# A change to a kernel

A Trainium2 kernel in Tile for eight cores. Each change is traced through the code before it is run; then its result is given, and at the end why.

## The inputs

From the reference program:

~~~python
kernel_name = 'mk_cond_resid_d2_seqx_r2_b13ec0'
~~~

The reference program's inputs, by name, type and shape, before any split over the cores:

~~~text
x: bfloat16 [8, 1024, 512]
cond_512: bfloat16 [8, 256]
L0_cond_weight: bfloat16 [512, 512]
L0_cond_bias: bfloat16 [512]
L0_cond_affine_w: bfloat16 [512, 256]
L0_cond_affine_b: bfloat16 [512]
L1_cond_k_aff_w: bfloat16 [512, 256]
L1_cond_k_aff_b: bfloat16 [512]
L1_cond_k_w: bfloat16 [512, 512]
L1_cond_k_b: bfloat16 [512]
L1_cond_o_aff_w: bfloat16 [512, 256]
L1_cond_o_aff_b: bfloat16 [512]
L1_cond_o_w: bfloat16 [512, 512]
L1_cond_o_b: bfloat16 [512]
~~~

## The kernel

This version passes the check below.

~~~python
import math
from contextlib import ExitStack
from concourse import mybir
from concourse.libnrt import PhysicalAddress, get_dma_mask_from_physical, logical_to_physical_core_id
from concourse.masks import make_identity
F32 = mybir.dt.float32
BF16 = mybir.dt.bfloat16
ACT = mybir.ActivationFunctionType
ALU = mybir.AluOpType
AX = mybir.AxisListType.X
P = 128
B, L, C, H, D = 8, 1024, 512, 16, 32
CT = C // P
CH = 512
NCH = L // CH
NS = 4
NG = 16
ALL = ("core_a", "core_b", "hbm")
SCALE = 1.0 / math.sqrt(D)
BIG = 30000.0
def input_shard_spec():
    return {"x": (ALL, None, None), "cond_512": (ALL, None)}
def kernel(tc, ins, outs):
    nc = tc.nc
    out = outs[0]
    x, cond = ins["x"], ins["cond_512"]
    Ws = [ins["L0_cond_weight"], ins["L1_cond_k_w"], ins["L1_cond_o_w"]]
    As = [ins["L0_cond_affine_w"], ins["L1_cond_k_aff_w"], ins["L1_cond_o_aff_w"]]
    vecs = [ins["L0_cond_affine_b"], ins["L0_cond_bias"], ins["L1_cond_k_aff_b"], ins["L1_cond_k_b"],
            ins["L1_cond_o_aff_b"]]
    o_b = ins["L1_cond_o_b"]
    with ExitStack() as st:
        const = st.enter_context(tc.tile_pool(name="const", bufs=1))
        work = st.enter_context(tc.tile_pool(name="work", bufs=2))
        rcv = st.enter_context(tc.tile_pool(name="rcv", bufs=1))
        psT = st.enter_context(tc.psum_pool(name="psT", bufs=2))
        psX = st.enter_context(tc.psum_pool(name="psX", bufs=3))
        pieces = [(0, 0, C), (1, 0, 256), (1, 256, 512)]
        oall = [const.tile([P, 4, o1 - o0], BF16, name=f"oall{n}_{o0}") for n, o0, o1 in pieces]
        with tc.manual_schedule():
            body(tc, nc, const, work, psT, psX, oall, x, cond, Ws, As, vecs, o_b)
        ev = [rcv.tile([P, B, 4, o1 - o0], BF16, name=f"ev{n}_{o0}") for n, o0, o1 in pieces]
        pid = nc.sync.partition_id()
        with tc.collective(replica_groups=[list(range(8))], shared_outs=[e[:] for e in ev], sems=len(pieces)) as cc:
            for arm in tc.SwitchCoreId([mybir.EngineType.Pool]):
                rank = arm.logical % 8
                first = arm.logical - rank
                phys = [logical_to_physical_core_id(first + r, arm.node_id_4, trn_type="TRN2") for r in range(8)]
                pa = PhysicalAddress.from_phys(phys[0])
                masks = [get_dma_mask_from_physical(ps, phys[0]) for ps in phys]
                total = sum(bin(m).count("1") for m in masks)
                for i, (n, o0, o1) in enumerate(pieces):
                    cc.remote_dma(ev[i][:, rank], oall[i][:], remote_sem=cc.sems[i], pid=pa.pnc,
                                  routing_id=pa.rid, dma_engine_mask=masks[rank])
                if rank == 0:
                    for i, (n, o0, o1) in enumerate(pieces):
                        cc.wait_inc(cc.sems[i], total, acquire=[ev[i][:]])
            with tc.If(pid == 0):
                for i, (n, o0, o1) in enumerate(pieces):
                    dst = out[:, CH * n:CH * n + CH, :].rearrange("b (p q) o -> p b q o", q=4)
                    if o1 - o0 == C:
                        for hb in range(2):
                            bs = slice(4 * hb, 4 * hb + 4)
                            nc.sync.dma_start(out=dst[:, bs].rearrange("p b q o -> p b (q o)"),
                                              in_=ev[i][:, bs].rearrange("p b q o -> p b (q o)"))
                    else:
                        for q in range(4):
                            nc.sync.dma_start(out=dst[:, :, q, o0:o1], in_=ev[i][:, :, q])
def body(tc, nc, const, work, psT, psX, oall, x, cond, Ws, As, vecs, o_b):
    def tile(shape, dt, name):
        return const.tile(shape, dt, name=name)
    aff = [const.tile([P, CT, 256], BF16, name="aff", bufs=2) for i in range(3)]
    Wn = [const.tile([P, CT, C], BF16, name="Wn", bufs=2) for i in range(3)]
    xs = tile([P, 2 * NCH, 2, C], BF16, "xs")
    wbc = tile([P, 256], BF16, "wbc")
    vrow = tile([20, P], BF16, "vrow")
    orow = tile([P, C], BF16, "orow")
    ident = tile([P, P], BF16, "ident")
    ones = tile([P, P], BF16, "ones")
    def ldw(eng, i):
        eng.dma_start(out=Wn[i][:], in_=Ws[i].rearrange("(t p) s -> p t s", p=P))
    def lda(eng, i):
        eng.dma_start(out=aff[i][:], in_=As[i].rearrange("(t p) s -> p t s", p=P))
    def ldv(eng, i):
        eng.dma_start(out=vrow[4 * i:4 * i + 4, :], in_=vecs[i].rearrange("(t p) -> t p", p=P))
    def ldx(eng, n):
        eng.dma_start(out=xs[:, 2 * n:2 * n + 2].rearrange("p a e c -> p a (e c)"),
                      in_=x[0, CH * n:CH * n + CH, :].rearrange("(a p e) c -> p a (e c)", p=P, e=2))
    mhalf = tile([P, CT], F32, "mhalf")
    nc.gpsimd.memset(mhalf[:], -0.5)
    nc.vector.memset(ones[:], 1.0)
    nc.vector.memset(orow[:], 0.0)
    make_identity(nc, ident[:])
    nc.sync.dma_start(out=wbc[:], in_=cond[0:1, :].to_broadcast([P, 256]))
    lda(nc.scalar, 0)
    ldv(nc.sync, 0)
    ldw(nc.scalar, 0)
    ldx(nc.sync, 0)
    ldv(nc.sync, 1)
    ldv(nc.sync, 2)
    ldv(nc.sync, 3)
    ldv(nc.sync, 4)
    lda(nc.sync, 1)
    ldw(nc.sync, 1)
    ldx(nc.sync, 1)
    lda(nc.sync, 2)
    ldw(nc.sync, 2)
    for c in range(4):
        nc.sync.dma_start(out=orow[32 * c:32 * c + 1, :], in_=o_b.rearrange("(a c) -> a c", a=1))
    i16 = tile([P, 16], BF16, "i16")
    blk = tile([P, 8], BF16, "blk")
    mP = tile([P, 4], F32, "mP")
    mL = tile([P, 4], F32, "mL")
    B16 = tile([P, P], BF16, "B16")
    E32 = tile([P, D], BF16, "E32")
    vcol = tile([P, 20], F32, "vcol")
    style = tile([P, 3, CT], F32, "style")
    s2 = tile([P, 3, CT], BF16, "s2")
    demod = tile([P, 3, CT], F32, "demod")
    WT = [tile([P, CT, C], BF16, f"WT{i}") for i in range(3)]
    Wo4 = tile([P, 4, CT, C], BF16, "Wo4")
    Zp = [tile([P, P, 48], BF16, f"Zp{i}") for i in range(NCH)]
    x1T = [tile([P, CT, CH], BF16, f"x1T{n}") for n in range(NCH)]
    gains = [1.0 / 16.0, 1.0, 1.0]
    vofs = [0, 8, 16]
    def do_style(i):
        for t in range(CT):
            junk = work.tile([P, 256], BF16, name="junk")
            nc.vector.tensor_tensor_reduce(
                out=junk[:], in0=aff[i][:, t, :], in1=wbc[:], op0=ALU.mult, op1=ALU.add,
                scale=gains[i], scalar=vcol[:, vofs[i] + t:vofs[i] + t + 1], accum_out=style[:, i, t:t + 1])
        nc.vector.tensor_mul(s2[:, i, :], style[:, i, :], style[:, i, :])
    def transposes(i):
        pt = psX.tile([P, CT, C], BF16, name="pX")
        for ct in range(CT):
            for ot in range(CT):
                nc.tensor.transpose(pt[:, ct, ot * P:(ot + 1) * P], Wn[i][:, ot, ct * P:(ct + 1) * P], ident[:])
        return pt
    def squares(i, pt):
        sq = work.tile([P, CT, C], BF16, name="sq", bufs=1)
        for ct in range(CT):
            nc.scalar.activation(sq[:, ct, :], pt[:, ct, :], ACT.Square)
        return sq
    def demods(i, sq):
        pd = psT.tile([P, CT], F32, name="pT")
        for ot in range(CT):
            for ct in range(CT):
                nc.tensor.matmul(pd[:, ot:ot + 1], lhsT=sq[:, ct, ot * P:(ot + 1) * P], rhs=s2[:, i, ct:ct + 1],
                                 start=ct == 0, stop=ct == CT - 1)
        tmp = work.tile([P, CT], F32, name="tmp")
        nc.vector.tensor_scalar(out=tmp[:], in0=pd[:], scalar1=1e-8, scalar2=None, op0=ALU.add)
        nc.gpsimd.tensor_tensor(out=demod[:, i, :], in0=tmp[:], in1=mhalf[:], op=ALU.pow)
    def styled(i, pt):
        for ct in range(CT):
            nc.vector.tensor_scalar(out=WT[i][:, ct, :], in0=pt[:, ct, :], scalar1=style[:, i, ct:ct + 1],
                                    scalar2=None, op0=ALU.mult)
    def scaled(i):
        dg = work.tile([P, CT, P], BF16, name="dg", bufs=1)
        for ot in range(CT):
            nc.vector.tensor_scalar(out=dg[:, ot, :], in0=ident[:], scalar1=demod[:, i, ot:ot + 1], scalar2=None,
                                    op0=ALU.mult)
        for ct in range(CT):
            pt = psT.tile([P, 512], F32, name="pT")
            for ot in range(CT):
                nc.tensor.matmul(pt[:, ot * P:(ot + 1) * P], lhsT=Wn[i][:, ot, ct * P:(ct + 1) * P],
                                 rhs=dg[:, ot, :], start=True, stop=True, skip_group_check=True)
            if ct % 2:
                nc.vector.tensor_scalar(out=WT[i][:, ct, :], in0=pt[:], scalar1=style[:, i, ct:ct + 1],
                                        scalar2=None, op0=ALU.mult)
            else:
                nc.scalar.activation(WT[i][:, ct, :], pt[:], ACT.Copy, scale=style[:, i, ct:ct + 1])
    def xpose(n):
        xT = work.tile([P, CT, CH], BF16, name="xT")
        for c in range(4):
            cc, ch = c // 2, c % 2
            pt = psT.tile([P, CT, P], BF16, name="pT")
            for ct in range(CT):
                nc.tensor.transpose(pt[:, ct, :], xs[:, 2 * n + ch, cc, ct * P:(ct + 1) * P], ident[:])
            nc.scalar.copy(out=xT[:, :, c * P:(c + 1) * P], in_=pt[:])
        return xT
    def l0(n, xT, ots):
        for ot in ots:
            ps = psT.tile([P, CH], F32, name="pT")
            y = work.tile([P, CH], BF16, name="y")
            for ct in range(CT):
                nc.tensor.matmul(ps[:], lhsT=WT[0][:, ct, ot * P:(ot + 1) * P], rhs=xT[:, ct, :],
                                 start=ct == 0, stop=ct == CT - 1)
            nc.scalar.activation(y[:], ps[:], ACT.Identity, bias=vcol[:, 4 + ot:5 + ot], scale=demod[:, 0, ot:ot + 1])
            nc.vector.tensor_scalar(out=y[:], in0=y[:], scalar1=-256.0, scalar2=256.0, op0=ALU.max, op1=ALU.min)
            nc.vector.tensor_add(x1T[n][:, ot, :], y[:], xT[:, ot, :])
    kTs = {}
    def kproj(n, ots):
        if n not in kTs:
            kTs[n] = work.tile([P, CT, CH], BF16, name="kT", bufs=1)
        kT = kTs[n]
        for ot in ots:
            ps = psT.tile([P, CH], F32, name="pT")
            for ct in range(CT):
                nc.tensor.matmul(ps[:], lhsT=WT[1][:, ct, ot * P:(ot + 1) * P], rhs=x1T[n][:, ct, :],
                                 start=ct == 0, stop=ct == CT - 1)
            nc.scalar.activation(kT[:, ot, :], ps[:], ACT.Identity, bias=vcol[:, 12 + ot:13 + ot],
                                 scale=demod[:, 1, ot:ot + 1])
    Lt = {}
    def select(n, rs):
        kT = kTs[n]
        for r in rs:
            sr = slice(32 * r, 32 * r + 32)
            ps = psT.tile([P, CT, P], F32, name="pT")
            for c in range(4):
                nc.tensor.matmul(ps[32 * c:32 * c + 32], lhsT=ident[sr, sr],
                                 rhs=kT[sr, :, P * c:P * c + P], start=True, stop=True, skip_group_check=True)
            zo = Zp[n][:, :, r:16:4].rearrange("p t i -> p i t")
            if r % 2:
                nc.vector.tensor_copy(out=zo, in_=ps[:])
            else:
                nc.scalar.copy(out=zo, in_=ps[:])
    def expand(n, s):
        Lt[n, s] = work.tile([P, 32, 4, 16], BF16, name="L", bufs=2)
        ts = slice(32 * s, 32 * s + 32)
        for c in range(4):
            nc.vector.tensor_scalar(out=Lt[n, s][:, :, c, :], in0=Zp[n][:, ts, 0:16], scalar1=mL[:, c:c + 1], scalar2=None,
                                    op0=ALU.mult)
    def scores(n, s):
        px = psX.tile([P, 2, 512], F32, name="pX")
        for g in range(NG):
            for e in range(2):
                t = 32 * s + 2 * g + e
                nc.tensor.matmul(px[64 * e:64 * e + 64, g // 8, 48 * (g % 8):48 * (g % 8) + 48],
                                 lhsT=Lt[n, s][:, t - 32 * s].rearrange("p c j -> p (c j)"), rhs=Zp[n][:, t, :],
                                 start=g % 8 == 0, stop=False, skip_group_check=True)
        sv = px[:, :, 0:384].rearrange("p k (g w) -> p k g w", w=48)
        nm = work.tile([P, 2, 8], BF16, name="nm", bufs=3)
        nc.vector.tensor_reduce(out=nm[:], in_=sv[:, :, :, 0:16], axis=AX, op=ALU.max, negate=True)
        dm = work.tile([P, NG, 16], BF16, name="dm", bufs=3)
        nc.vector.tensor_tensor(out=dm[:], in0=i16[:].unsqueeze(1).to_broadcast([P, NG, 16]),
                                in1=nm[:].rearrange("p k g -> p (k g)").unsqueeze(2).to_broadcast([P, NG, 16]),
                                op=ALU.mult)
        Vn = V[(NS * n + s) % 3]
        nc.scalar.copy(out=Vn[:, :, 0:32].rearrange("p (k g) d -> p k g d", k=2), in_=sv[:, :, :, 16:48])
        return px, sv, dm, Vn
    V = [tile([P, NG, 33], BF16, f"V{i}") for i in range(3)]
    def softmax(px, sv, dm, Vn):
        for k in range(2):
            nc.tensor.matmul(sv[:, k, :, 0:16], lhsT=B16[:], rhs=dm[:, 8 * k:8 * k + 8, :], start=False, stop=True,
                             skip_group_check=True)
        pe = work.tile([P, 2, 8, 16], BF16, name="pe", bufs=3)
        nc.scalar.activation(pe[:], sv[:, :, :, 0:16], ACT.Exp, scale=SCALE)
        pbd = work.tile([P, NG, 4, 16], BF16, name="pbd", bufs=3)
        for c in range(4):
            nc.vector.tensor_scalar(out=pbd[:, :, c, :], in0=pe[:].rearrange("p k g q -> p (k g) q"),
                                    scalar1=mP[:, c:c + 1], scalar2=None, op0=ALU.mult)
        return px, pbd, Vn
    aTs = {}
    def attn(n, s, px, pbd, Vn):
        if s == 0:
            aTs[n] = work.tile([P, H, P], BF16, name="aT")
        for g in range(NG):
            for e in range(2):
                es = slice(64 * e, 64 * e + 64)
                nc.tensor.matmul(px[es, g // 8, 33 * (g % 8):33 * (g % 8) + 33],
                                 lhsT=pbd[es, g].rearrange("p c q -> p (c q)"), rhs=Vn[es, g, :],
                                 start=True, stop=True, skip_group_check=True)
        av = px[:, :, 0:264].rearrange("p k (g d) -> p k g d", d=33)
        rd = work.tile([P, 2, 8], F32, name="rd")
        nc.vector.reciprocal(rd[:], av[:, :, :, 32])
        an = work.tile([P, 2, 8, D], BF16, name="an")
        nc.vector.tensor_tensor(out=an[:], in0=av[:, :, :, 0:32], in1=rd[:].unsqueeze(3).to_broadcast([P, 2, 8, D]),
                                op=ALU.mult)
        nc.vector.transpose(out=aTs[n][:].rearrange("p h (e u) -> p u e h", e=2)[:, 16 * s:16 * s + 16],
                            in_=an[:].rearrange("p k g d -> p (k g d)"))
    def ostart(n, o0, o1):
        w = o1 - o0
        pq = psX.tile([P, 2, 512], F32, name="pX")
        pt = [psT.tile([P, 512], F32, name="pT") for _ in range(2)]
        po = [pq[:, 0, 0:w], pq[:, 1, 0:w], pt[0][:, 0:w], pt[1][:, 0:w]]
        xv = x1T[n][:].rearrange("p f (a e u g) -> p f a g e u", a=2, e=2, g=2)
        for Q in range(4):
            g, cc = Q // 2, Q % 2
            for i, ft in enumerate(range(o0 // P, o1 // P)):
                nc.tensor.matmul(po[Q][:, i * P:(i + 1) * P], lhsT=xv[:, ft, cc, g], rhs=ident[:],
                                 start=i == 0, stop=False, skip_group_check=True)
        for Q in range(4):
            s = slice(32 * Q, 32 * Q + 32)
            nc.tensor.matmul(po[Q], lhsT=ones[s, :], rhs=orow[s, o0:o1], start=False, stop=False, skip_group_check=True)
        return po
    def oheads(n, po, o0, o1, hs):
        for h in hs:
            for Q in range(4):
                s = slice(32 * Q, 32 * Q + 32)
                nc.tensor.matmul(po[Q], lhsT=aTs[n][s, h, :], rhs=Wo4[s, h % 4, h // 4, o0:o1],
                                 start=False, stop=h == H - 1, skip_group_check=True)
    def oend(i, po):
        for Q in range(4):
            if Q % 2:
                nc.vector.tensor_copy(out=oall[i][:, Q], in_=po[Q])
            else:
                nc.scalar.copy(out=oall[i][:, Q], in_=po[Q])
    with nc.allow_low_precision("sums of one 1 and zeros"):
        nc.vector.tensor_reduce(out=i16[:], in_=ident[:].rearrange("p (a q) -> p q a", q=16), axis=AX, op=ALU.add)
        nc.vector.tensor_reduce(out=blk[:], in_=ident[:].rearrange("p (a q) -> p a q", q=16), axis=AX, op=ALU.add)
        nc.vector.tensor_reduce(out=E32[:], in_=ident[:].rearrange("p (a q) -> p q a", q=D), axis=AX, op=ALU.add)
    nc.vector.tensor_reduce(out=mP[:], in_=blk[:].rearrange("p (a t) -> p t a", t=4), axis=AX, op=ALU.add)
    nc.vector.tensor_reduce(out=mL[:], in_=blk[:].rearrange("p (a t) -> p a t", t=2), axis=AX, op=ALU.add)
    nc.vector.tensor_copy(out=B16[:].rearrange("p (a q) -> p a q", q=16), in_=blk[:].unsqueeze(2).to_broadcast([P, 8, 16]))
    for i in range(3):
        nc.gpsimd.memset(V[i][:, :, 32:33], 1.0)
    for n in range(NCH):
        nc.gpsimd.tensor_copy(out=Zp[n][:, :, 16:48], in_=E32[:].unsqueeze(1).to_broadcast([P, P, D]))
    pt0 = transposes(0)
    pv = psT.tile([P, 20], BF16, name="pT")
    nc.tensor.transpose(pv[:], vrow[:], ident[0:20, 0:20])
    nc.vector.tensor_copy(out=vcol[:], in_=pv[:])
    xTA = xpose(0)
    do_style(0)
    styled(0, pt0)
    sq0 = squares(0, pt0)
    demods(0, sq0)
    pt1 = transposes(1)
    do_style(1)
    l0(0, xTA, range(4))
    styled(1, pt1)
    sq1 = squares(1, pt1)
    demods(1, sq1)
    xTB = xpose(1)
    kproj(0, range(4))
    l0(1, xTB, range(2))
    select(0, range(4))
    expand(0, 0)
    expand(0, 1)
    do_style(2)
    pt2 = transposes(2)
    ex = [(n, s) for n in range(NCH) for s in range(NS)]
    sc, sm = {}, {}
    po = None
    for i in range(len(ex) + 1):
        if i == 4:
            select(1, range(4))
            expand(1, 0)
            expand(1, 1)
        if i < len(ex):
            sc[i] = scores(*ex[i])
        if i in (0, 1):
            expand(0, i + 2)
        if i in (4, 5):
            expand(1, i - 2)
        if i == 0:
            sq2 = squares(2, pt2)
            demods(2, sq2)
        if i == 1:
            scaled(2)
            for c in range(4):
                for r in range(4):
                    nc.sync.dma_start(out=Wo4[32 * c:32 * c + 32, r], in_=WT[2][32 * r:32 * r + 32])
        if i == 2:
            l0(1, xTB, range(2, 4))
        if i == 3:
            kproj(1, range(4))
        if i >= 1:
            attn(*ex[i - 1], *sm.pop(i - 1))
        if i == 5:
            po = ostart(0, 0, C)
        if 5 <= i <= 8:
            oheads(0, po, 0, C, range(4 * (i - 5), 4 * (i - 5) + 4))
        if i == 8:
            oend(0, po)
        if i < len(ex):
            sm[i] = softmax(*sc.pop(i))
    for o0 in (0, 256):
        po = ostart(1, o0, o0 + 256)
        oheads(1, po, o0, o0 + 256, range(H))
        oend(1 + o0 // 256, po)
~~~

## The check

Each version is built for the chip and then run in the instruction-level simulator with its race detector on. The run must end, and the outputs must be finite and agree with the reference within bounds. A version can fail by a data race, a semaphore race, a deadlock, NaN or inf, wrong values, a read of memory that it has not written, or a refusal by the build. The simulator fills memory that was never written with NaN and refuses most reads of bytes that still belong to an earlier tile. Tile gives a tile its slot at its first write; tiles of one tag take their slots in the order in which the code first writes them, while other ready work may be reordered; a deadlock over slots is found when the kernel is built.

## Change 1, to the kernel above

~~~diff
--- before.py
+++ after.py
@@ -11,9 +11,10 @@
 P = 128
 B, L, C, H, D = 8, 1024, 512, 16, 32
 CT = C // P
-CH = 512
+CH = 256
 NCH = L // CH
-NS = 4
+NS = 2
+CS = CH // 4
 NG = 16
 ALL = ("core_a", "core_b", "hbm")
 SCALE = 1.0 / math.sqrt(D)
@@ -35,13 +36,12 @@
         rcv = st.enter_context(tc.tile_pool(name="rcv", bufs=1))
         psT = st.enter_context(tc.psum_pool(name="psT", bufs=2))
         psX = st.enter_context(tc.psum_pool(name="psX", bufs=3))
-        pieces = [(0, 0, C), (1, 0, 256), (1, 256, 512)]
-        oall = [const.tile([P, 4, o1 - o0], BF16, name=f"oall{n}_{o0}") for n, o0, o1 in pieces]
+        oall = [const.tile([P, 4, 256], BF16, name=f"oall{n}") for n in range(NCH)]
         with tc.manual_schedule():
             body(tc, nc, const, work, psT, psX, oall, x, cond, Ws, As, vecs, o_b)
-        ev = [rcv.tile([P, B, 4, o1 - o0], BF16, name=f"ev{n}_{o0}") for n, o0, o1 in pieces]
+        ev = [rcv.tile([P, B, 4, 256], BF16, name=f"ev{n}") for n in range(NCH)]
         pid = nc.sync.partition_id()
-        with tc.collective(replica_groups=[list(range(8))], shared_outs=[e[:] for e in ev], sems=len(pieces)) as cc:
+        with tc.collective(replica_groups=[list(range(8))], shared_outs=[e[:] for e in ev], sems=NCH) as cc:
             for arm in tc.SwitchCoreId([mybir.EngineType.Pool]):
                 rank = arm.logical % 8
                 first = arm.logical - rank
@@ -49,31 +49,27 @@
                 pa = PhysicalAddress.from_phys(phys[0])
                 masks = [get_dma_mask_from_physical(ps, phys[0]) for ps in phys]
                 total = sum(bin(m).count("1") for m in masks)
-                for i, (n, o0, o1) in enumerate(pieces):
-                    cc.remote_dma(ev[i][:, rank], oall[i][:], remote_sem=cc.sems[i], pid=pa.pnc,
+                for n in range(NCH):
+                    cc.remote_dma(ev[n][:, rank], oall[n][:], remote_sem=cc.sems[n], pid=pa.pnc,
                                   routing_id=pa.rid, dma_engine_mask=masks[rank])
                 if rank == 0:
-                    for i, (n, o0, o1) in enumerate(pieces):
-                        cc.wait_inc(cc.sems[i], total, acquire=[ev[i][:]])
+                    for n in range(NCH):
+                        cc.wait_inc(cc.sems[n], total, acquire=[ev[n][:]])
             with tc.If(pid == 0):
-                for i, (n, o0, o1) in enumerate(pieces):
-                    dst = out[:, CH * n:CH * n + CH, :].rearrange("b (p q) o -> p b q o", q=4)
-                    if o1 - o0 == C:
-                        for hb in range(2):
-                            bs = slice(4 * hb, 4 * hb + 4)
-                            nc.sync.dma_start(out=dst[:, bs].rearrange("p b q o -> p b (q o)"),
-                                              in_=ev[i][:, bs].rearrange("p b q o -> p b (q o)"))
-                    else:
-                        for q in range(4):
-                            nc.sync.dma_start(out=dst[:, :, q, o0:o1], in_=ev[i][:, :, q])
+                for n in range(NCH):
+                    dst = out[:, CH * n:CH * n + CH, :].rearrange("b (w q) o -> w b q o", q=4)
+                    for q in range(4):
+                        for e in range(2):
+                            nc.sync.dma_start(out=dst[:, :, q, 256 * e:256 * e + 256],
+                                              in_=ev[n][64 * e:64 * e + 64, :, q])
 def body(tc, nc, const, work, psT, psX, oall, x, cond, Ws, As, vecs, o_b):
     def tile(shape, dt, name):
         return const.tile(shape, dt, name=name)
     aff = [const.tile([P, CT, 256], BF16, name="aff", bufs=2) for i in range(3)]
     Wn = [const.tile([P, CT, C], BF16, name="Wn", bufs=2) for i in range(3)]
-    xs = tile([P, 2 * NCH, 2, C], BF16, "xs")
+    xs = tile([P, NCH, 2, C], BF16, "xs")
     wbc = tile([P, 256], BF16, "wbc")
-    vrow = tile([20, P], BF16, "vrow")
+    vrow = [tile([8, P], BF16, "vrow0"), tile([12, P], BF16, "vrow1")]
     orow = tile([P, C], BF16, "orow")
     ident = tile([P, P], BF16, "ident")
     ones = tile([P, P], BF16, "ones")
@@ -82,29 +78,32 @@
     def lda(eng, i):
         eng.dma_start(out=aff[i][:], in_=As[i].rearrange("(t p) s -> p t s", p=P))
     def ldv(eng, i):
-        eng.dma_start(out=vrow[4 * i:4 * i + 4, :], in_=vecs[i].rearrange("(t p) -> t p", p=P))
+        r = 4 * (i if i < 2 else i - 2)
+        eng.dma_start(out=vrow[i >= 2][r:r + 4, :], in_=vecs[i].rearrange("(t p) -> t p", p=P))
     def ldx(eng, n):
-        eng.dma_start(out=xs[:, 2 * n:2 * n + 2].rearrange("p a e c -> p a (e c)"),
-                      in_=x[0, CH * n:CH * n + CH, :].rearrange("(a p e) c -> p a (e c)", p=P, e=2))
+        eng.dma_start(out=xs[:, n].rearrange("p e c -> p (e c)"),
+                      in_=x[0, CH * n:CH * n + CH, :].rearrange("(p e) c -> p (e c)", e=2))
     mhalf = tile([P, CT], F32, "mhalf")
     nc.gpsimd.memset(mhalf[:], -0.5)
     nc.vector.memset(ones[:], 1.0)
     nc.vector.memset(orow[:], 0.0)
     make_identity(nc, ident[:])
-    nc.sync.dma_start(out=wbc[:], in_=cond[0:1, :].to_broadcast([P, 256]))
+    ldw(nc.scalar, 0)
     lda(nc.scalar, 0)
     ldv(nc.sync, 0)
-    ldw(nc.scalar, 0)
+    nc.sync.dma_start(out=wbc[:], in_=cond[0:1, :].to_broadcast([P, 256]))
+    ldv(nc.sync, 1)
     ldx(nc.sync, 0)
-    ldv(nc.sync, 1)
+    lda(nc.sync, 1)
+    ldw(nc.sync, 1)
     ldv(nc.sync, 2)
     ldv(nc.sync, 3)
     ldv(nc.sync, 4)
-    lda(nc.sync, 1)
-    ldw(nc.sync, 1)
     ldx(nc.sync, 1)
+    ldx(nc.sync, 2)
     lda(nc.sync, 2)
     ldw(nc.sync, 2)
+    ldx(nc.sync, 3)
     for c in range(4):
         nc.sync.dma_start(out=orow[32 * c:32 * c + 1, :], in_=o_b.rearrange("(a c) -> a c", a=1))
     i16 = tile([P, 16], BF16, "i16")
@@ -119,7 +118,7 @@
     demod = tile([P, 3, CT], F32, "demod")
     WT = [tile([P, CT, C], BF16, f"WT{i}") for i in range(3)]
     Wo4 = tile([P, 4, CT, C], BF16, "Wo4")
-    Zp = [tile([P, P, 48], BF16, f"Zp{i}") for i in range(NCH)]
+    Zp = [tile([P, CS, 48], BF16, f"Zp{i}") for i in range(2)]
     x1T = [tile([P, CT, CH], BF16, f"x1T{n}") for n in range(NCH)]
     gains = [1.0 / 16.0, 1.0, 1.0]
     vofs = [0, 8, 16]
@@ -170,63 +169,60 @@
             else:
                 nc.scalar.activation(WT[i][:, ct, :], pt[:], ACT.Copy, scale=style[:, i, ct:ct + 1])
     def xpose(n):
-        xT = work.tile([P, CT, CH], BF16, name="xT")
-        for c in range(4):
-            cc, ch = c // 2, c % 2
+        xT = work.tile([P, CT, CH], BF16, name="xT", bufs=3)
+        for cc in range(2):
             pt = psT.tile([P, CT, P], BF16, name="pT")
             for ct in range(CT):
-                nc.tensor.transpose(pt[:, ct, :], xs[:, 2 * n + ch, cc, ct * P:(ct + 1) * P], ident[:])
-            nc.scalar.copy(out=xT[:, :, c * P:(c + 1) * P], in_=pt[:])
+                nc.tensor.transpose(pt[:, ct, :], xs[:, n, cc, ct * P:(ct + 1) * P], ident[:])
+            nc.scalar.copy(out=xT[:, :, cc * P:(cc + 1) * P], in_=pt[:])
         return xT
-    def l0(n, xT, ots):
-        for ot in ots:
-            ps = psT.tile([P, CH], F32, name="pT")
-            y = work.tile([P, CH], BF16, name="y")
+    def l0(n, xT, o2):
+        ps = psT.tile([P, 2, CH], F32, name="pT")
+        y = work.tile([P, 2, CH], BF16, name="y")
+        for k in range(2):
+            ot = 2 * o2 + k
             for ct in range(CT):
-                nc.tensor.matmul(ps[:], lhsT=WT[0][:, ct, ot * P:(ot + 1) * P], rhs=xT[:, ct, :],
+                nc.tensor.matmul(ps[:, k, :], lhsT=WT[0][:, ct, ot * P:(ot + 1) * P], rhs=xT[:, ct, :],
                                  start=ct == 0, stop=ct == CT - 1)
-            nc.scalar.activation(y[:], ps[:], ACT.Identity, bias=vcol[:, 4 + ot:5 + ot], scale=demod[:, 0, ot:ot + 1])
-            nc.vector.tensor_scalar(out=y[:], in0=y[:], scalar1=-256.0, scalar2=256.0, op0=ALU.max, op1=ALU.min)
-            nc.vector.tensor_add(x1T[n][:, ot, :], y[:], xT[:, ot, :])
-    kTs = {}
-    def kproj(n, ots):
-        if n not in kTs:
-            kTs[n] = work.tile([P, CT, CH], BF16, name="kT", bufs=1)
-        kT = kTs[n]
-        for ot in ots:
-            ps = psT.tile([P, CH], F32, name="pT")
-            for ct in range(CT):
-                nc.tensor.matmul(ps[:], lhsT=WT[1][:, ct, ot * P:(ot + 1) * P], rhs=x1T[n][:, ct, :],
-                                 start=ct == 0, stop=ct == CT - 1)
-            nc.scalar.activation(kT[:, ot, :], ps[:], ACT.Identity, bias=vcol[:, 12 + ot:13 + ot],
-                                 scale=demod[:, 1, ot:ot + 1])
+            nc.scalar.activation(y[:, k, :], ps[:, k, :], ACT.Identity, bias=vcol[:, 4 + ot:5 + ot],
+                                 scale=demod[:, 0, ot:ot + 1])
+        nc.vector.tensor_scalar(out=y[:], in0=y[:], scalar1=-256.0, scalar2=256.0, op0=ALU.max, op1=ALU.min)
+        nc.vector.tensor_add(x1T[n][:, 2 * o2:2 * o2 + 2, :], y[:], xT[:, 2 * o2:2 * o2 + 2, :])
+    def kproj(n):
+        kT = work.tile([P, CT, CH], BF16, name="kT")
+        for o2 in range(2):
+            ps = psT.tile([P, 2, CH], F32, name="pT")
+            for k in range(2):
+                ot = 2 * o2 + k
+                for ct in range(CT):
+                    nc.tensor.matmul(ps[:, k, :], lhsT=WT[1][:, ct, ot * P:(ot + 1) * P], rhs=x1T[n][:, ct, :],
+                                     start=ct == 0, stop=ct == CT - 1)
+                nc.scalar.activation(kT[:, ot, :], ps[:, k, :], ACT.Identity, bias=vcol[:, 12 + ot:13 + ot],
+                                     scale=demod[:, 1, ot:ot + 1])
+        return kT
     Lt = {}
-    def select(n, rs):
-        kT = kTs[n]
-        for r in rs:
-            sr = slice(32 * r, 32 * r + 32)
-            ps = psT.tile([P, CT, P], F32, name="pT")
-            for c in range(4):
-                nc.tensor.matmul(ps[32 * c:32 * c + 32], lhsT=ident[sr, sr],
-                                 rhs=kT[sr, :, P * c:P * c + P], start=True, stop=True, skip_group_check=True)
-            zo = Zp[n][:, :, r:16:4].rearrange("p t i -> p i t")
-            if r % 2:
-                nc.vector.tensor_copy(out=zo, in_=ps[:])
-            else:
-                nc.scalar.copy(out=zo, in_=ps[:])
-    def expand(n, s):
-        Lt[n, s] = work.tile([P, 32, 4, 16], BF16, name="L", bufs=2)
-        ts = slice(32 * s, 32 * s + 32)
+    def select(n, kT):
+        for r2 in range(2):
+            ps = psT.tile([P, 2, CT, CS], F32, name="pT")
+            for k in range(2):
+                r = 2 * r2 + k
+                sr = slice(32 * r, 32 * r + 32)
+                for c in range(4):
+                    nc.tensor.matmul(ps[32 * c:32 * c + 32, k], lhsT=ident[sr, sr],
+                                     rhs=kT[sr, :, CS * c:CS * c + CS], start=True, stop=True, skip_group_check=True)
+            nc.scalar.copy(out=Zp[n % 2][:, :, 0:16].rearrange("p t (i r) -> p r i t", r=4)[:, 2 * r2:2 * r2 + 2],
+                           in_=ps[:])
+        Lt[n] = work.tile([P, CS, 4, 16], BF16, name="L")
         for c in range(4):
-            nc.vector.tensor_scalar(out=Lt[n, s][:, :, c, :], in0=Zp[n][:, ts, 0:16], scalar1=mL[:, c:c + 1], scalar2=None,
-                                    op0=ALU.mult)
+            nc.vector.tensor_scalar(out=Lt[n][:, :, c, :], in0=Zp[n % 2][:, :, 0:16], scalar1=mL[:, c:c + 1],
+                                    scalar2=None, op0=ALU.mult)
     def scores(n, s):
         px = psX.tile([P, 2, 512], F32, name="pX")
         for g in range(NG):
             for e in range(2):
                 t = 32 * s + 2 * g + e
                 nc.tensor.matmul(px[64 * e:64 * e + 64, g // 8, 48 * (g % 8):48 * (g % 8) + 48],
-                                 lhsT=Lt[n, s][:, t - 32 * s].rearrange("p c j -> p (c j)"), rhs=Zp[n][:, t, :],
+                                 lhsT=Lt[n][:, t].rearrange("p c j -> p (c j)"), rhs=Zp[n % 2][:, t, :],
                                  start=g % 8 == 0, stop=False, skip_group_check=True)
         sv = px[:, :, 0:384].rearrange("p k (g w) -> p k g w", w=48)
         nm = work.tile([P, 2, 8], BF16, name="nm", bufs=3)
@@ -253,7 +249,7 @@
     aTs = {}
     def attn(n, s, px, pbd, Vn):
         if s == 0:
-            aTs[n] = work.tile([P, H, P], BF16, name="aT")
+            aTs[n] = work.tile([P, H, CS], BF16, name="aT")
         for g in range(NG):
             for e in range(2):
                 es = slice(64 * e, 64 * e + 64)
@@ -268,33 +264,34 @@
                                 op=ALU.mult)
         nc.vector.transpose(out=aTs[n][:].rearrange("p h (e u) -> p u e h", e=2)[:, 16 * s:16 * s + 16],
                             in_=an[:].rearrange("p k g d -> p (k g d)"))
-    def ostart(n, o0, o1):
-        w = o1 - o0
-        pq = psX.tile([P, 2, 512], F32, name="pX")
-        pt = [psT.tile([P, 512], F32, name="pT") for _ in range(2)]
-        po = [pq[:, 0, 0:w], pq[:, 1, 0:w], pt[0][:, 0:w], pt[1][:, 0:w]]
+    def oproj(n):
+        px = [psX.tile([P, 2, 512], F32, name="pX") for _ in range(2)]
+        po = [px[Q // 2][:, Q % 2, 0:256] for Q in range(4)]
         xv = x1T[n][:].rearrange("p f (a e u g) -> p f a g e u", a=2, e=2, g=2)
         for Q in range(4):
             g, cc = Q // 2, Q % 2
-            for i, ft in enumerate(range(o0 // P, o1 // P)):
-                nc.tensor.matmul(po[Q][:, i * P:(i + 1) * P], lhsT=xv[:, ft, cc, g], rhs=ident[:],
+            for ft in range(CT):
+                es = slice(64 * (ft // 2), 64 * (ft // 2) + 64)
+                i = ft % 2
+                nc.tensor.matmul(po[Q][es, i * P:(i + 1) * P], lhsT=xv[:, ft, cc, g], rhs=ident[:],
                                  start=i == 0, stop=False, skip_group_check=True)
-        for Q in range(4):
-            s = slice(32 * Q, 32 * Q + 32)
-            nc.tensor.matmul(po[Q], lhsT=ones[s, :], rhs=orow[s, o0:o1], start=False, stop=False, skip_group_check=True)
-        return po
-    def oheads(n, po, o0, o1, hs):
-        for h in hs:
+        for h in range(-1, H):
             for Q in range(4):
                 s = slice(32 * Q, 32 * Q + 32)
-                nc.tensor.matmul(po[Q], lhsT=aTs[n][s, h, :], rhs=Wo4[s, h % 4, h // 4, o0:o1],
-                                 start=False, stop=h == H - 1, skip_group_check=True)
-    def oend(i, po):
-        for Q in range(4):
-            if Q % 2:
-                nc.vector.tensor_copy(out=oall[i][:, Q], in_=po[Q])
+                for e in range(2):
+                    es = slice(64 * e, 64 * e + 64)
+                    os_ = slice(256 * e, 256 * e + 256)
+                    if h < 0:
+                        nc.tensor.matmul(po[Q][es], lhsT=ones[s, 0:64], rhs=orow[s, os_], start=False, stop=False,
+                                         skip_group_check=True)
+                    else:
+                        nc.tensor.matmul(po[Q][es], lhsT=aTs[n][s, h, :], rhs=Wo4[s, h % 4, h // 4, os_],
+                                         start=False, stop=h == H - 1, skip_group_check=True)
+        for k in range(2):
+            if n == NCH - 1 and k:
+                nc.vector.tensor_copy(out=oall[n][:, 2 * k:2 * k + 2], in_=px[k][:, :, 0:256])
             else:
-                nc.scalar.copy(out=oall[i][:, Q], in_=po[Q])
+                nc.scalar.copy(out=oall[n][:, 2 * k:2 * k + 2], in_=px[k][:, :, 0:256])
     with nc.allow_low_precision("sums of one 1 and zeros"):
         nc.vector.tensor_reduce(out=i16[:], in_=ident[:].rearrange("p (a q) -> p q a", q=16), axis=AX, op=ALU.add)
         nc.vector.tensor_reduce(out=blk[:], in_=ident[:].rearrange("p (a q) -> p a q", q=16), axis=AX, op=ALU.add)
@@ -304,68 +301,57 @@
     nc.vector.tensor_copy(out=B16[:].rearrange("p (a q) -> p a q", q=16), in_=blk[:].unsqueeze(2).to_broadcast([P, 8, 16]))
     for i in range(3):
         nc.gpsimd.memset(V[i][:, :, 32:33], 1.0)
-    for n in range(NCH):
-        nc.gpsimd.tensor_copy(out=Zp[n][:, :, 16:48], in_=E32[:].unsqueeze(1).to_broadcast([P, P, D]))
+    for n in range(2):
+        nc.gpsimd.tensor_copy(out=Zp[n][:, :, 16:48], in_=E32[:].unsqueeze(1).to_broadcast([P, CS, D]))
+    pv = psT.tile([P, 8], BF16, name="pT")
+    nc.tensor.transpose(pv[:], vrow[0][:], ident[0:8, 0:8])
+    nc.vector.tensor_copy(out=vcol[:, 0:8], in_=pv[:])
     pt0 = transposes(0)
-    pv = psT.tile([P, 20], BF16, name="pT")
-    nc.tensor.transpose(pv[:], vrow[:], ident[0:20, 0:20])
-    nc.vector.tensor_copy(out=vcol[:], in_=pv[:])
-    xTA = xpose(0)
     do_style(0)
+    sq0 = squares(0, pt0)
+    xT = {0: xpose(0)}
     styled(0, pt0)
-    sq0 = squares(0, pt0)
     demods(0, sq0)
+    pw = psT.tile([P, 12], BF16, name="pT")
+    nc.tensor.transpose(pw[:], vrow[1][:], ident[0:12, 0:12])
+    nc.vector.tensor_copy(out=vcol[:, 8:20], in_=pw[:])
     pt1 = transposes(1)
     do_style(1)
-    l0(0, xTA, range(4))
+    sq1 = squares(1, pt1)
+    l0(0, xT[0], 0)
+    l0(0, xT[0], 1)
     styled(1, pt1)
-    sq1 = squares(1, pt1)
     demods(1, sq1)
-    xTB = xpose(1)
-    kproj(0, range(4))
-    l0(1, xTB, range(2))
-    select(0, range(4))
-    expand(0, 0)
-    expand(0, 1)
-    do_style(2)
-    pt2 = transposes(2)
-    ex = [(n, s) for n in range(NCH) for s in range(NS)]
-    sc, sm = {}, {}
-    po = None
-    for i in range(len(ex) + 1):
-        if i == 4:
-            select(1, range(4))
-            expand(1, 0)
-            expand(1, 1)
-        if i < len(ex):
-            sc[i] = scores(*ex[i])
-        if i in (0, 1):
-            expand(0, i + 2)
-        if i in (4, 5):
-            expand(1, i - 2)
-        if i == 0:
+    xT[1] = xpose(1)
+    kT = kproj(0)
+    l0(1, xT[1], 0)
+    select(0, kT)
+    l0(1, xT[1], 1)
+    xT[2] = xpose(2)
+    for n in range(NCH):
+        sc = [scores(n, s) for s in range(NS)]
+        if n == 0:
+            do_style(2)
+            pt2 = transposes(2)
             sq2 = squares(2, pt2)
+        if n + 2 < NCH:
+            l0(n + 2, xT[n + 2], 0)
+        sm = [softmax(*v) for v in sc]
+        if n == 0:
             demods(2, sq2)
-        if i == 1:
+        if n + 2 < NCH:
+            l0(n + 2, xT[n + 2], 1)
+        for s in range(NS):
+            attn(n, s, *sm[s])
+        if n + 1 < NCH:
+            kT = kproj(n + 1)
+        if n == 0:
             scaled(2)
             for c in range(4):
                 for r in range(4):
                     nc.sync.dma_start(out=Wo4[32 * c:32 * c + 32, r], in_=WT[2][32 * r:32 * r + 32])
-        if i == 2:
-            l0(1, xTB, range(2, 4))
-        if i == 3:
-            kproj(1, range(4))
-        if i >= 1:
-            attn(*ex[i - 1], *sm.pop(i - 1))
-        if i == 5:
-            po = ostart(0, 0, C)
-        if 5 <= i <= 8:
-            oheads(0, po, 0, C, range(4 * (i - 5), 4 * (i - 5) + 4))
-        if i == 8:
-            oend(0, po)
-        if i < len(ex):
-            sm[i] = softmax(*sc.pop(i))
-    for o0 in (0, 256):
-        po = ostart(1, o0, o0 + 256)
-        oheads(1, po, o0, o0 + 256, range(H))
-        oend(1 + o0 // 256, po)
+        if n + 3 < NCH:
+            xT[n + 3] = xpose(n + 3)
+        if n + 1 < NCH:
+            select(n + 1, kT)
+        oproj(n)
~~~

### Trace

1. The hunks, in order.
   - Constants: CH 512→256, NCH 2→4, NS 4→2, CS = 64.
   - Collective: four `oall{n}`/`ev{n}` pieces with four semaphores, and output DMAs by `q` and column half `e`.
   - Loads: `xs` is `[P, NCH, 2, C]`, `vrow` is split into 8 and 12 rows, and the DMA order changes.
   - `Zp`: two buffers of `[P, 64, 48]`, indexed `n % 2`.
   - `xpose`: two tiles per chunk, tag `xT` bufs 3.
   - `l0`/`kproj`: two `ot` per `pT` bank; `kT` bufs 2.
   - `select`: two `r` per `pT` tile, with `expand` folded in as one `L` tile per chunk.
   - `attn`: `aT` is `[P, H, 64]`.
   - `oproj`: replaces `ostart`/`oheads`/`oend`, on two `pX` tiles with 64-partition halves.
   - Main loop: reordered per chunk.

2. Token order. `(p e) c` puts token 2p+e in partition p. `xpose` writes column 128cc+p. With `(a e u g)` on 256 columns, u = 32 and p = 64e+2u+g, so the token is 128e+4u+2g+cc. Thus Q = 2g+cc is token mod 4, and 32e+u is token // 4. The store uses `(w q) o -> w b q o` with `ev[n][64 * e:64 * e + 64, :, q]`, which is w with q, and shapes `[64, 8, 256]` agree on both sides. The mapping is right.

3. Attention indices. Block c of `kT` is columns 64c..64c+63, c = 2a+e. In `scores`, t = 32s+2g+e reaches 0..31 for s=0 and 32..63 for s=1, inside `Zp` and `Lt[n]`. `attn` writes u = 16s..16s+15 of 32, so two trips fill `aT`. After the 32×32 transpose the partition block is 2·e+a, which equals Q. `aTs[n][s, h, :]` is 64 columns in order (e u), matching the output partition.

4. `vrow`. Rows 0..7 come from vectors 0 and 1, and go to `vcol[:, 0:8]`. Vectors 2..4 land at rows 0, 4 and 8 of `vrow[1]`, and go to `vcol[:, 8:20]`. `do_style(0)` reads 0..3 after `pv`; `l0` reads 4..7; `do_style(1)` reads 8..11 after `pw`; `kproj` reads 12..15. Every byte is written before it is read.

5. Slots. PSUM is 3×2 banks for `pX` plus 2 for `pT`, eight in all. `pX` goes pt0→0, pt1→1, scores(0,0)→2, scores(0,1)→0, pt2→1, oproj(0)→1 and 2, scores(1,0)→0, scores(1,1)→1. Slot 0 is free at scores(0,1) because `styled(0)` and `squares(0)` are earlier. Slots 1 and 2 are free at `oproj(0)` because `squares(2)` and both `attn` calls are earlier. `xT[3]` takes the slot of `xT[0]` after both `l0(0)` calls. No engine waits on work queued behind itself. `lda(2)` on sync waits for `do_style(0)`, whose inputs were issued ahead of it. No cycle appears.

6. SBUF. `ev` stays 64 KiB per partition, `Zp` falls from 24 to 12 KiB, `L` grows by 8 KiB, `aT` falls by 4, and `xT` falls by 2. The total does not grow.

7. `l0`/`kproj` halves. `ps` is 2·256·4 = 2048 bytes, one bank. Group k=0 ends before k=1's `start` clears the bank's bits, so no open sum is lost. The ScalarE read of `ps[:, k, :]` for k=0 lies in the bank TensorE writes next. The two are different engines on one tile, so Tile's bank tracking orders them. All these matmuls use K = 128.

8. `oproj`. For each Q, ft=0 and ft=2 have `start` on partition halves 0..63 and 64..127: different quadrants, so neither clears the other's bits. ft=1 and ft=3 find clear bits and overwrite. The ones and head matmuls use rows 32Q..32Q+31. Does that mix row tiles in a bank? `po[Q]` is `px[Q // 2][:, Q % 2, 0:256]`, a separate bank per Q, so one row tile meets one bank. The two `e` halves differ in column tile, which may share a bank. Closed by the bank per Q.

9. `attn`. Rows `es` write partitions `es`, so row tile 0 stays in quadrants 0–1 and row tile 64 in quadrants 2–3. The two never share a quadrant.

10. `select`. `ps = psT.tile([P, 2, CT, CS], F32, name="pT")` is 2·4·64·4 = 2048 bytes: one bank for both k. For r2=0, k=0: `sr` = 0..31, and four matmuls of N = 256 write quadrants 0..3, bytes 0..1023. For k=1: `sr` = 32..63, and four matmuls write the same quadrants, bytes 1024..2047. Is anything between k=0, c=0 and k=1, c=0?

11. Both are TensorE instructions with K = 32 and M = 32, in array tiles (0,0) and (32,0). The columns are disjoint, so no data dependence separates them, and no other engine's access lies between; the single `nc.scalar.copy` follows both k. Queue order is all they get. The Trainium skill's PSUM page says different row tiles must not access the same PSUM bank at once and that software must synchronise them; it measured two such writes in one bank and quadrant raising a collision or giving silently wrong sums. The TensorE page says matmuls in distinct row groups start about 4 ns apart and run concurrently. At N = 256 each streams for over 100 ns, so k=1's writes overlap k=0's in quadrant 0 of one bank, and likewise in quadrants 1..3.

12. In the version before, each `r` had its own `pT` tile, a full bank of 512 fp32, and `bufs=2` put neighbours in different banks; reuse waited for the evacuating copy. Merging two `r` into one tile removed that bank separation and that wait. For r2=1 the pair is rows 64..95 and 96..127, with the same overlap. It recurs for every chunk n = 0..3.

13. The evacuation's AP. `p t (i r) -> p r i t`, sliced to two r, is `[P, 2, 4, 64]`, matching `ps`. The values would be right if the writes did not collide.

14. Weighing. Steps 2–9 close on indices, slots, space and accumulation bits. The open fault is step 11, present from the first `select(0, kT)` on every schedule: two row tiles write one bank and quadrant with only queue order between them. It should be reported as a PSUM bank conflict before any output is compared. The remaining doubt is whether the detector treats TensorE pairs by row tile.

Verdict before the run: it fails with a data race (chance of passing: 22 in 100).

### Result

The version failed with a data race.

~~~text
concourse.bass_interp.WorkerRaceCondition: Worker process crashed during simulation: 1 (exit code 1), 2 (exit code 1), 3 (exit code 1), 4 (exit code 1), 5 (exit code 1), 6 (exit code 1), 7 (exit code 1), 8 (exit code 1)
Worker 1 raised bass_rust.PsumBankConflict: PSUM bank conflict (core 0): PE WRITE(pT_397) and the earlier PE WRITE(pT_397) both use PSUM bank 1, partitions 0-31, and nothing orders them: the earlier instruction is PE instruction #246 and engine PE is only synchronized with PE instructions through #236. PSUM collision: two Tensor Engine matmuls from different row tiles (stationary operands at SBUF partitions 0 and 32, tiling mode 32x32) write the same PSUM bank quadrant (partitions 0-31 and 0-31) without ordering. The PE array runs different row tiles of one tiling mode concurrently; on trn2 th [cut]
Prior Instruction I-398 :  PE Matmult out=[dt.float32@pT_397_set:[[512, 32], [1, 256]]] in=[dt.bfloat16@kT_360_set:[[1024, 32], [256, 4], [1, 64]], dt.bfloat16@ident_126_set:[[128, 32], [1, 32]]] start_tensor_calc=True stop_tensor_calc=True tile_size=(32, 32) tile_position=(0, 0) ldweights=False  layer=timed_kernel
Current Instruction I-402 :  PE Matmult out=[dt.float32@pT_397_set+256:[[512, 32], [1, 256]]] in=[dt.bfloat16@kT_360_set+32768:[[1024, 32], [256, 4], [1, 64]], dt.bfloat16@ident_126_set+4128:[[128, 32], [1, 32]]] start_tensor_calc=True stop_tensor_calc=True tile_size=(32, 32) tile_position=(32, 0) ldweights=False  layer=timed_kernel
Prior Instruction Traceback:
File "kernel.py", line 41, in kernel
body(tc, nc, const, work, psT, psX, oall, x, cond, Ws, As, vecs, o_b)
File "kernel.py", line 328, in body
select(0, kT)
File "kernel.py", line 211, in select
nc.tensor.matmul(ps[32 * c:32 * c + 32, k], lhsT=ident[sr, sr],
Current Instru
~~~

## Trying a fix

Step 11 found this fault. The message's I-398 and I-402 are `select`'s k=0 and k=1 matmuls of c=0, at tile positions (0, 0) and (32, 0), both on pT_397, bank 1, partitions 0-31. Contracting all 128 rows removes the row tiles and keeps the merged bank.

~~~diff
--- before.py
+++ after.py
@@ -209,6 +209,6 @@
                 sr = slice(32 * r, 32 * r + 32)
                 for c in range(4):
-                    nc.tensor.matmul(ps[32 * c:32 * c + 32, k], lhsT=ident[sr, sr],
-                                     rhs=kT[sr, :, CS * c:CS * c + CS], start=True, stop=True, skip_group_check=True)
+                    nc.tensor.matmul(ps[32 * c:32 * c + 32, k], lhsT=ident[:, sr],
+                                     rhs=kT[:, :, CS * c:CS * c + CS], start=True, stop=True, skip_group_check=True)
             nc.scalar.copy(out=Zp[n % 2][:, :, 0:16].rearrange("p t (i r) -> p r i t", r=4)[:, 2 * r2:2 * r2 + 2],
                            in_=ps[:])
~~~

With `lhsT=ident[:, sr]` every matmul of `select` spans all rows, so no two row tiles meet in the bank. Column m still picks row 32r+m; the other terms are zero times values `kproj` has written. Output shapes and slots do not change. The k=1 `start` clears only bits of finished sums. The remaining risk is a later fault, in the 64-column matmuls of `oproj` or the four-piece collective, that the early stop hid; both recount cleanly. Chance of passing: 87 in 100.

The patched version passed the check.

The run confirms that the message's row-tile pair was the fault and that nothing later fails the check; the patched version was not run on a chip. The patch cures the fault: `select` has no 32-row tiles left, and the shared bank and single copy per `r2` stay. The code shows no other place to mend: `oproj` keeps one bank per `Q`, and `attn` keeps its two row tiles in different quadrants.

## Why change 1 failed

The deciding rule, from the message and the Trainium skill's PSUM page, is that different row tiles of one tiling mode may not write one bank quadrant without ordering; queue order is not enough. Before the change each `r` had its own `pT` tile, a whole bank, and `bufs=2` made reuse wait for the copy. A chip would be harmed: that page measured error 1004 at four or more fp32 columns per matmul, and here there are 256.

The trace in hindsight. The forecast was right. Step 11, set up by the bank count in step 10, decided it. The result settles step 14's doubt "whether the detector treats TensorE pairs by row tile": it does. Step 12 correctly named the lost protection, one bank per `r`.

To carry over. When a change packs several matmuls with fewer than 128 contraction rows into one PSUM tile, list for each the start partition of the stationary operand and the bank and quadrant of its output. Two different row tiles of one tiling mode on one bank quadrant need real ordering, even in disjoint columns.
